# A change to a kernel

A Trainium2 kernel in raw Bass. Each change is traced through the code before it is run; then its result is given, and at the end why.

## The inputs

From the reference program:

~~~python
kernel_name = 'mk_seq_postln_d1_jaxref_r4_68da40'
~~~

The reference program's inputs, by name, type and shape:

~~~text
L0_attn_x: float32 [8, 2048, 256]
L0_attn_q_w: float32 [256, 256]
L0_attn_q_b: float32 [256]
L0_attn_k_w: float32 [256, 256]
L0_attn_k_b: float32 [256]
L0_attn_v_w: float32 [256, 256]
L0_attn_v_b: float32 [256]
L0_attn_conv_w: float32 [256, 1, 3]
L0_attn_conv_b: float32 [256]
L0_attn_out_w: float32 [256, 256]
L0_attn_out_b: float32 [256]
L0_ffn_ln_gamma: float32 [256]
L0_ffn_ln_beta: float32 [256]
L0_ffn_fc1_q: int32 [256, 1024]
L0_ffn_fc1_scales: float32 [2, 1024]
L0_ffn_fc1_bias: float32 [1024]
L0_ffn_fc2_q: int32 [1024, 256]
L0_ffn_fc2_scales: float32 [8, 256]
L0_ffn_fc2_bias: float32 [256]
~~~

## The kernel

This version passes the check below. Parts that the changes do not touch are left out, as marked.

~~~python
from contextlib import ExitStack
import concourse.bass as bass
from concourse import mybir
F32 = mybir.dt.float32
F32R = mybir.dt.float32r
I32 = mybir.dt.int32
ALU = mybir.AluOpType
ACT = mybir.ActivationFunctionType
AX = mybir.AxisListType
P = 128
B, N, C = 8, 2048, 256
H, D = 16, 16
NK = N // 2
F = 1024
QB = 512
NB = B * N // QB
BPB = N // QB
CC = C // P
FC = F // P
TT = QB // P
KB = QB // 2
KT = NK // P
G = 4
HG = H // G
KMAX = 3 * D
VC = 2 * D
# ... lines 27 to 30 left out
NCOLS = B1_C + FC
OB_R, B2_R, S1_R, S2_R = 0, C, 2 * C, 2 * C + CC * F
NROWS = S2_R + FC * C
def build_layer(nc, x, wq_t, wk_t, wv_t, wo_t, w1_q, w2_q, cols, rows, out):
    x_blk = x.rearrange("(n t p) c -> n p t c", t=TT, p=P)
    out_blk = out.rearrange("(n t p) c -> n p t c", t=TT, p=P)
    scratch = lambda name, shape: nc.dram_tensor(name, shape, F32, kind="Internal").ap()
    q_hi_d, q_lo_d = scratch("q_hi_d", [NB, C, QB]), scratch("q_lo_d", [NB, C, QB])
    k_hi_d, k_lo_d = scratch("k_hi_d", [B, C, NK]), scratch("k_lo_d", [B, C, NK])
    v_d = scratch("v_d", [B, NK, H * VC])
    o_d = scratch("o_d", [NB, H, VC, QB])
    rden_d = scratch("rden_d", [NB, H, QB])
    with ExitStack() as whole:
        keep = lambda name, shape, dt=F32: whole.enter_context(nc.sbuf_tensor(name, shape, dt))
        col = keep("col", [P, NCOLS])
        ident = keep("ident", [P, P])
        wo = keep("wo", [P, CC, C])
        w1_hi, w1_lo = keep("w1_hi", [P, CC, F], F32R), keep("w1_lo", [P, CC, F], F32R)
        w2_hi, w2_lo = keep("w2_hi", [P, FC, C], F32R), keep("w2_lo", [P, FC, C], F32R)
        b1, b1_half = keep("b1", [P, FC]), keep("b1_half", [P, FC])
        ob = keep("ob", [P, TT, C])
        b2_half = keep("b2_half", [P, TT, C])
        qb_scaled = keep("qb_scaled", [P, CC])
        minus_half = keep("minus_half", [P, TT])
        wq, wk, wv = (keep(n, [P, CC, C]) for n in ("wq", "wk", "wv"))
# ... lines 56 to 59 left out
def stage(nc):
    ctx = ExitStack()
    sb = lambda name, shape, dt=F32: ctx.enter_context(nc.sbuf_tensor(name, shape, dt))
    ps = lambda name, shape: ctx.enter_context(nc.psum_tensor(name, shape, F32))
    sem = lambda name: ctx.enter_context(nc.semaphore(name))
    return ctx, sb, ps, sem
def setup(nc, e):
    col, ident, wo, b1, b1_half, ob, b2_half = (e[k] for k in ("col", "ident", "wo", "b1", "b1_half", "ob", "b2_half"))
    w1_hi, w1_lo, w2_hi, w2_lo, qb_scaled, minus_half = (
        e[k] for k in ("w1_hi", "w1_lo", "w2_hi", "w2_lo", "qb_scaled", "minus_half"))
    ctx, sb, ps, sem = stage(nc)
    with ctx:
        row = sb("row", [1, NROWS])
        w1_int, w2_int = sb("w1_int", [P, CC, F], I32), sb("w2_int", [P, FC, C], I32)
        w1_f, w2_f = sb("w1_f", [P, CC, F]), sb("w2_f", [P, FC, C])
        w1_g = sb("w1_g", [P, CC, F])
        ones, half, quarter = sb("ones", [P, P]), sb("half", [1, P]), sb("quarter", [1, P])
        vb_wide = sb("vb_wide", [P, CC, P])
        scale_ps = [ps(f"scale_ps{i}", [P, 512]) for i in range(2)]
        ob_ps, b2_ps, b1_ps = ps("ob_ps", [P, C]), ps("b2_ps", [P, C]), ps("b1_ps", [P, FC])
        loaded, consts, masked = sem("loaded"), sem("consts"), sem("masked")
        scale_up, scale_used, dve_step = sem("scale_up"), sem("scale_used"), sem("dve_step")
        vb_up, w1_up, bias_up = sem("vb_up"), sem("w1_up"), sem("bias_up")
        loads = [(col[:, :], e["cols"]), (row[:, :], e["rows"]), (wo[:, :, :], e["wo_t"]),
# ... lines 84 to 86 left out
        NS = (CC * F + FC * C) // 512
# ... lines 88 to 99 left out
        def _(pool):
            pool.memset(ident[:, :], 0.0).then_inc(masked, 1)
            pool.memset(ones[:, :], 1.0).then_inc(consts, 1)
            pool.memset(half[:, :], 0.5).then_inc(consts, 1)
# ... lines 104 to 109 left out
        def _(pe):
# ... lines 111 to 119 left out
            for c in range(CC):
                pe.matmul(ob_ps[:, :], vb_wide[:, c, :], wo[:, c, :], start=c == 0, stop=False)
            pe.matmul(ob_ps[:, :], ones[0:1, :], row[:, OB_R:OB_R + C], start=False, stop=True).then_inc(bias_up, 1)
            pe.matmul(b2_ps[:, :], half[:, :], row[:, B2_R:B2_R + C], start=True, stop=True).then_inc(bias_up, 1)
            pe.wait_ge(w1_up, W1S)
            for f in range(FC):
                for c in range(CC):
                    last = pe.matmul(b1_ps[:, f:f + 1], w1_f[:, c, f * P:(f + 1) * P], col[:, BE_C + c:BE_C + c + 1],
                                     start=c == 0, stop=c == CC - 1)
            last.then_inc(bias_up, 1)
        @block.vector
        def _(dve):
            dve.wait_ge(consts, 4)
            dve.wait_ge(loaded, all_loaded)
            for c in range(CC):
                dve.tensor_scalar(vb_wide[:, c, :], ones[:, :], col[:, VB_C + c:VB_C + c + 1], None,
                                  ALU.mult).then_inc(vb_up, 1)
            dve.tensor_scalar(qb_scaled[:, :], col[:, QB_C:QB_C + CC], float(D) ** -0.5, None, ALU.mult)
            steps = 0
            for i in range(NS):
                dve.wait_ge(scale_up, i + 1)
                if i < W1S:
                    c, at = divmod(512 * i, F)
                    cut = (slice(None), c, slice(at, at + 512))
                    ints, full, hi, lo = w1_int[cut], w1_f[cut], w1_hi[cut], w1_lo[cut]
                    scales = scale_ps[i % 2][:, :]
                else:
                    k = 2 * (i - W1S)
                    cut = (slice(None), slice(k, k + 2), slice(None))
                    ints, full, hi, lo = w2_int[cut], w2_f[cut], w2_hi[cut], w2_lo[cut]
                    scales = scale_ps[i % 2][:, :].rearrange("p (a n) -> p a n", a=2)
                deq = dve.scalar_tensor_tensor(out=full, in0=ints, scalar=-128.0, in1=scales, op0=ALU.add, op1=ALU.mult)
                deq.then_inc(scale_used, 1)
                dve.wait_ge(scale_used, i + 1)
                if i < W1S:
                    dve.sem_inc(w1_up, 1)
                    g = w1_g[cut]
                    dve.tensor_scalar(g, full, col[:, GA_C + c:GA_C + c + 1], None, ALU.mult).then_inc(dve_step, 1)
# ... lines 158 to 163 left out
                dve.tensor_tensor(lo, full, hi.bitcast(F32), ALU.subtract)
            dve.wait_ge(bias_up, 3)
            for t in range(TT):
                dve.tensor_copy(ob[:, t, :], ob_ps[:, :])
                dve.tensor_copy(b2_half[:, t, :], b2_ps[:, :])
            dve.tensor_tensor(b1[:, :], b1_ps[:, :], col[:, B1_C:B1_C + FC], ALU.add).then_inc(dve_step, 1)
            dve.wait_ge(dve_step, steps + 1)
            dve.tensor_scalar(b1_half[:, :], b1[:, :], 0.5, None, ALU.mult)
def project(nc, e):
    x_blk, col, ident, wq, wk, wv, qb_scaled = (e[k] for k in ("x_blk", "col", "ident", "wq", "wk", "wv", "qb_scaled"))
    q_hi_d, q_lo_d, k_hi_d, k_lo_d, v_d = (e[k] for k in ("q_hi_d", "q_lo_d", "k_hi_d", "k_lo_d", "v_d"))
    ctx, sb, ps, sem = stage(nc)
    with ctx:
        two = range(2)
        x_in = [sb(f"x_in{i}", [P, TT, C]) for i in two]
        x_t = [sb(f"x_t{i}", [P, CC, QB + 1]) for i in two]
        conv = [sb(f"conv{i}", [P, CC, KB]) for i in two]
        acc = [sb(f"acc{i}", [P, CC, KB]) for i in two]
        q_f = [sb(f"q_f{i}", [P, CC, QB]) for i in two]
        q_hi = [sb(f"q_hi{i}", [P, CC, QB], F32R) for i in two]
        q_lo = [sb(f"q_lo{i}", [P, CC, QB], F32R) for i in two]
# ... lines 185 to 187 left out
        v_f = [sb(f"v_f{i}", [P, KB // P, H, VC]) for i in two]
        xt_ps = [ps(f"xt_ps{c}", [P, QB]) for c in range(CC)]
        q_ps = [ps(f"q_ps{c}", [P, QB]) for c in range(CC)]
        k_ps, v_ps = ps("k_ps", [P, CC, KB]), ps("v_ps", [P, KB // P, C])
        x_loaded = [sem(f"x_loaded{i}") for i in two]
        stored = [sem(f"stored{i}") for i in two]
        turned, xt_up, edge_up, acc_up, conv_up = (sem(n) for n in ("turned", "xt_up", "edge_up", "acc_up", "conv_up"))
        q_mm, k_mm, v_mm = sem("q_mm"), sem("k_mm"), sem("v_mm")
        q_up, k_up, v_up = sem("q_up"), sem("k_up"), sem("v_up")
        hi_up, lo_up, ones_up = sem("hi_up"), sem("lo_up"), sem("ones_up")
        begun = sem("sp_begun1")
# ... lines 199 to 201 left out
        def _(sp):
            def load(m, j):
                sp.wait_ge(turned, CC * (m + 1))
                sp.wait_ge(begun, 1)
                sp.dma_start(x_in[j % 2][:, :, :], x_blk[m]).then_inc(x_loaded[j % 2], 16)
            def store(b, j):
                m, i = BPB * b + j, j % 2
                sp.wait_ge(lo_up, 2 * m + 3)
                sp.wait_ge(begun, 1)
                sp.wait_ge(v_up, m + 2)
                sp.wait_ge(begun, 1)
                by_row = lambda a: a.rearrange("(c p) n -> p c n", p=P)
                sp.dma_start(by_row(q_hi_d[m]), q_hi[i][:, :, :].bitcast(F32)).then_inc(stored[i], 16)
                sp.dma_start(by_row(q_lo_d[m]), q_lo[i][:, :, :].bitcast(F32)).then_inc(stored[i], 16)
                keys = slice(j * KB, (j + 1) * KB)
                sp.dma_start(by_row(k_hi_d[b])[:, :, keys], k_hi[i][:, :, :].bitcast(F32)).then_inc(stored[i], 16)
                sp.dma_start(by_row(k_lo_d[b])[:, :, keys], k_lo[i][:, :, :].bitcast(F32)).then_inc(stored[i], 16)
                sp.dma_start(by_row(v_d[b][keys, :]), v_f[i][:, :, :, :].rearrange("p t h c -> p t (h c)"))\
                    .then_inc(stored[i], 16)
            sp.sem_inc(begun, 1)
            for given in (edge_up, q_mm, lo_up, conv_up, v_mm, k_up, v_up, *stored):
                sp.sem_inc(given, 1)
            sp.sem_inc(turned, CC * 2)
            load(0, 0)
            with sp.Fori(0, B - 1) as b:
                for j in range(BPB):
                    load(BPB * b + j + 1, j + 1)
                    store(b, j)
            for j in range(BPB):
                if j + 1 < BPB:
                    load(BPB * (B - 1) + j + 1, j + 1)
                store(B - 1, j)
            for i in two:
                sp.wait_ge(stored[i], 1 + ST * NB // 2)
        @block.tensor
        def _(pe):
            with pe.Fori(0, B) as b:
                for j in range(BPB):
                    m, i = BPB * b + j, j % 2
                    pe.wait_ge(x_loaded[i], 16 * (BPB // 2) * b + 16 * (j // 2 + 1))
                    for c in range(CC):
                        pe.wait_ge(xt_up, CC * m + c - CC + 1 + CC)
                        for t in range(TT):
                            last = pe.transpose(xt_ps[c][:, t * P:(t + 1) * P], x_in[i][:, t, c * P:(c + 1) * P],
                                                ident[:, :])
                        last.then_inc(turned, 1)
                    pe.wait_ge(xt_up, CC * m + 2 * CC)
                    for h in range(CC):
                        pe.wait_ge(q_up, CC * m + h + 1)
                        for c in range(CC):
                            last = pe.matmul(q_ps[h][:, :], wq[:, c, h * P:(h + 1) * P], x_t[i][:, c, 1:QB + 1],
                                             start=c == 0, stop=c == CC - 1)
                        last.then_inc(q_mm, 1)
                    pe.wait_ge(conv_up, 1 + CC * m + CC)
                    pe.wait_ge(k_up, 1 + CC * m)
                    for h in range(CC):
                        for c in range(CC):
                            last = pe.matmul(k_ps[:, h, :], wk[:, c, h * P:(h + 1) * P], conv[i][:, c, :],
                                             start=c == 0, stop=c == CC - 1)
                    last.then_inc(k_mm, 1)
                    pe.wait_ge(v_up, 1 + m)
                    for t in range(KB // P):
                        for c in range(CC):
                            last = pe.matmul(v_ps[:, t, :], conv[i][:, c, t * P:(t + 1) * P], wv[:, c, :],
                                             start=c == 0, stop=c == CC - 1)
                    last.then_inc(v_mm, 1)
        @block.scalar
        def _(act):
            act.sem_inc(xt_up, CC)
            act.sem_inc(q_up, CC)
            act.wait_ge(ones_up, 2)
            with act.Fori(0, B) as b:
                for j in range(BPB):
# ... lines 275 to 278 left out
                    for c in range(CC):
                        act.wait_ge(turned, CC * m + c + 1 + 2 * CC)
                        nc.scalar.activation(x_t[i][:, c, 1:QB + 1], xt_ps[c][:, :], ACT.Copy).then_inc(xt_up, 1)
                    act.wait_ge(lo_up, 1 + 2 * m)
                    for h in range(CC):
                        act.wait_ge(q_mm, 1 + CC * m + h + 1)
                        nc.scalar.activation(q_f[i][:, h, :], q_ps[h][:, :], ACT.Identity,
                                             bias=qb_scaled[:, h:h + 1], scale=float(D) ** -0.5).then_inc(q_up, 1)
                    act.wait_ge(k_mm, m + 1)
                    for h in range(CC):
                        nc.scalar.activation(k_f[i][:, h, :], k_ps[:, h, :], ACT.Identity,
                                             bias=col[:, KB_C + h:KB_C + h + 1]).then_inc(k_up, 1)
                    act.wait_ge(stored[i], 1 + before)
                    act.wait_ge(v_mm, 1 + m + 1)
                    nc.scalar.activation(v_f[i][:, :, :, 0:D], v_ps[:, :, :].rearrange("p t (h d) -> p t h d", h=H),
                                         ACT.Copy).then_inc(v_up, 1)
        @block.vector
        def _(dve):
            with dve.Fori(0, B) as b:
                for j in range(BPB):
# ... lines 299 to 303 left out
                    else:
                        dve.tensor_copy(x_t[i][:, :, 0:1], x_t[1 - i][:, :, QB:QB + 1]).then_inc(edge_up, 1)
# ... lines 306 to 309 left out
                    for c in range(CC):
                        dve.tensor_scalar(acc[0][:, c, :], x_t[i][:, c, 0:QB:2], w(c, 0), col[:, CB_C + c:CB_C + c + 1],
                                          ALU.mult, ALU.add).then_inc(acc_up, 1)
                    for c in range(CC):
                        dve.wait_ge(acc_up, 2 * CC * m + c + 1)
                        dve.scalar_tensor_tensor(out=acc[1][:, c, :], in0=x_t[i][:, c, 1:QB:2], scalar=w(c, 1),
                                                 in1=acc[0][:, c, :], op0=ALU.mult, op1=ALU.add).then_inc(acc_up, 1)
                    for c in range(CC):
                        dve.wait_ge(acc_up, 2 * CC * m + CC + c + 1)
                        dve.scalar_tensor_tensor(out=conv[i][:, c, :], in0=x_t[i][:, c, 2:QB + 1:2], scalar=w(c, 2),
                                                 in1=acc[1][:, c, :], op0=ALU.mult, op1=ALU.add).then_inc(conv_up, 1)
# ... lines 321 to 326 left out
        def _(pool):
            for i in two:
                pool.memset(v_f[i][:, :, :, :], 1.0).then_inc(ones_up, 1)
            with pool.Fori(0, B) as b:
                for j in range(BPB):
# ... lines 332 to 334 left out
                    pool.tensor_tensor(q_lo[i][:, :, :], q_f[i][:, :, :], q_hi[i][:, :, :].bitcast(F32),
                                       ALU.subtract).then_inc(lo_up, 1)
                    pool.wait_ge(hi_up, 2 * m + 2)
                    pool.tensor_tensor(k_lo[i][:, :, :], k_f[i][:, :, :], k_hi[i][:, :, :].bitcast(F32),
                                       ALU.subtract).then_inc(lo_up, 1)
def attention(nc, e):
    q_hi_d, q_lo_d, k_hi_d, k_lo_d, v_d, o_d, ident = (
        e[k] for k in ("q_hi_d", "q_lo_d", "k_hi_d", "k_lo_d", "v_d", "o_d", "ident"))
    ctx, sb, ps, sem = stage(nc)
    with ctx:
        two, groups = range(2), range(G)
        RING = 3
        q_s = [sb(f"q_s{g}", [P, HG, QB], F32R) for g in groups]
        k_s = [sb(f"k_s{g}", [P, 2, NK], F32R) for g in groups]
        v_s = [sb(f"v_s{g}", [P, KT, HG, VC]) for g in groups]
        probs = [sb(f"probs{i}", [P, HG, QB]) for i in two]
        half_max = [sb(f"half_max{i}", [P, TT * HG, 2]) for i in two]
        neg_max = [sb(f"neg_max{i}", [P, TT * HG]) for i in two]
        max_row = [sb(f"max_row{i}", [HG, QB], F32R) for i in two]
        o_sb = [sb(f"o_sb{i}", [P, QB]) for i in two]
        score_ps = [ps(f"score_ps{i}", [P, 2, QB]) for i in two]
        spare_ps = [ps(f"spare_ps{i}", [P, QB]) for i in range(RING)]
        pv_ps = ps("pv_ps", [P, QB])
        q_loaded = [sem(f"q_loaded{g}") for g in groups]
        kv_loaded = [sem(f"kv_loaded{g}") for g in groups]
        m_loaded = [sem(f"m_loaded{g}") for g in groups]
        o_stored = [sem(f"o_stored{i}") for i in two]
        first_mm, first_used, maxed, turned, row_up = (
            sem(n) for n in ("first_mm", "first_used", "maxed", "max_turned", "row_up"))
        scored, exped, pv_done, o_up, ones_up = (sem(n) for n in ("scored", "exped", "pv_done", "o_up", "k_ones_up"))
        begun = sem("sp_begun2")
# ... lines 366 to 368 left out
        def bank(s, u):
            return spare_ps[(4 * s + u + (s - TURN - 1 + KT) // KT) % RING]
        assert (4 * STEPS + G) % RING == 0
        block = ctx.enter_context(nc.Block())
        @block.sync
        def _(sp):
            def load_q(n, g):
                for h in half_rows:
                    for r, src in enumerate((q_hi_d, q_hi_d, q_lo_d)):
# ... lines 378 to 380 left out
            def load_kv(b, g):
                for h in half_rows:
                    for r, src in enumerate((k_hi_d, k_lo_d, k_hi_d)):
# ... lines 384 to 413 left out
            sp.sem_inc(begun, 1)
            for given in (*o_stored, *m_loaded, o_up, row_up):
                sp.sem_inc(given, 1)
# ... lines 417 to 423 left out
            with sp.Fori(0, B - 1) as b:
# ... lines 425 to 428 left out
            for i in two:
                sp.wait_ge(o_stored[i], 1 + OS * NB * G // 2)
# ... lines 431 to 435 left out
        def _(pe):
            def first(n, part, u):
                g, r = part // KT % G, part % KT
                n1 = n + part // STEPS
# ... lines 440 to 442 left out
                s = part - LEAD
                if s % KT == TURN + 1 and u == RING - 1 and s > TURN - KT:
                    pe.wait_ge(row_up, 1 + G * n + (s - TURN - 1 + KT) // KT + 1)
                else:
                    near = s % KT == TURN + 1 and u < RING - 1
                    pe.wait_ge(first_used, 4 * (STEPS * n + part) + u + 1 + near)
# ... lines 449 to 451 left out
            def turn_max(n, s, more):
                g = (s - TURN) // KT + 1
                pe.wait_ge(maxed, G * n + g + 1)
                pe.wait_ge(first_used, 4 * STEPS * n + (4 * (s + LEAD) + 2 if more else 4 * STEPS) + RING)
                for t in range(TT):
                    last = pe.transpose(bank(s, 4)[0:HG, t * P:(t + 1) * P], neg_max[g % 2][:, t * HG:(t + 1) * HG],
                                        ident[:, :])
                last.then_inc(turned, 1)
            def scores(n, s, a):
# ... lines 461 to 465 left out
                for h in half_rows:
                    last = pe.matmul(score_ps[a][:, h, :], k_s[g][:, a, t * P:(t + 1) * P],
                                     q_s[g][:, 2 * a + h, :], start=True, stop=True)
                last.then_inc(scored, 1)
            def weigh(n, s):
# ... lines 471 to 474 left out
                for h in range(HG):
                    last = pe.matmul(pv_ps[h * VC:(h + 1) * VC, :], v_s[g][:, t, h, :], probs[s % 2][:, h, :],
                                     start=t == 0, stop=t == KT - 1)
                last.then_inc(pv_done, 1)
            def one_block(n, more):
                for s in range(STEPS):
                    ahead = more or s + LEAD < STEPS
                    follow = more or s + 1 < STEPS
# ... lines 483 to 495 left out
                    if s % KT == TURN and (more or s + KT < STEPS):
                        turn_max(n, s, more or s + LEAD < STEPS)
            pe.sem_inc(first_used, RING)
            pe.sem_inc(exped, 2)
            for part in range(LEAD):
                for u in range(4):
                    first(0, part, u)
                if part - LEAD == TURN - KT:
                    turn_max(0, part - LEAD, True)
            scores(0, 0, 0)
            scores(0, 0, 1)
            with pe.Fori(0, NB - 1) as n:
                one_block(n, True)
            one_block(NB - 1, False)
        @block.scalar
        def _(act):
            def exps(n, s):
                n, s = (n + 1, 0) if s == STEPS else (n, s)
                k = STEPS * n + s
                for a in range(2):
                    if a == 0:
                        act.wait_ge(pv_done, k + 1)
                    act.wait_ge(scored, 2 * k + a + 1)
                    nc.scalar.activation(probs[s % 2][:, 2 * a:2 * a + 2, :], score_ps[a][:, :, :], ACT.Exp)\
                        .then_inc(exped, 1)
            def one_block(n, more):
                for s in range(STEPS):
                    if more or s + 1 < STEPS:
                        exps(n, s + 1)
                    if s % KT == KT - 1:
                        g = s // KT
                        act.wait_ge(o_stored[g % 2], 1 + OS * 2 * n + OS * (g // 2))
                        act.wait_ge(pv_done, STEPS * n + s + 1 + 2)
                        nc.scalar.activation(o_sb[g % 2][:, :], pv_ps[:, :], ACT.Copy).then_inc(o_up, 1)
            act.sem_inc(pv_done, 2)
            exps(0, 0)
            with act.Fori(0, NB - 1) as n:
                one_block(n, True)
            one_block(NB - 1, False)
        @block.vector
        def _(dve):
            def maxima(n, part):
                g, r = part // KT % G, part % KT
                t, a = r // 2, r % 2
                for u in range(4):
                    h, keys = u % 2, u // 2
                    i = 4 * (STEPS * n + part) + u
                    dve.wait_ge(first_mm, i + 1)
                    c = t * HG + 2 * a + h
                    dve.reduce_max(half_max[g % 2][:, c, keys:keys + 1], bank(part - LEAD, u)[:, :], AX.X)\
                        .then_inc(first_used, 1)
                if r == KT - 1:
                    dve.wait_ge(first_used, 4 * (STEPS * n + part + 1) + RING)
                    dve.tensor_reduce(neg_max[g % 2][:, :], half_max[g % 2][:, :, :], AX.X, ALU.max, negate=True)\
                        .then_inc(maxed, 1)
            def rows(n, s):
                g = (s - TURN) // KT + 1
                n, g = (n + 1, 0) if g == G else (n, g)
                slot, full = (g - 2, n + 1) if g >= 2 else (g + 2, n)
                dve.wait_ge(m_loaded[slot], 1 + ML * full)
                dve.wait_ge(turned, G * n + g + 1)
                dve.tensor_copy(max_row[g % 2][:, :], bank(s, 4)[0:HG, :]).then_inc(row_up, 1)
            def one_block(n, more):
                for s in range(STEPS):
                    if more or s + LEAD < STEPS:
                        maxima(n, s + LEAD)
                    if s % KT == TURN and (more or s + KT < STEPS):
                        rows(n, s)
            for g in groups:
                dve.memset(k_s[g][2 * KMAX:P, :, :].bitcast(F32), 1.0).then_inc(ones_up, 1)
            for part in range(LEAD):
                maxima(0, part)
                if part - LEAD == TURN - KT:
                    rows(0, part - LEAD)
            with dve.Fori(0, NB - 1) as n:
                one_block(n, True)
            one_block(NB - 1, False)
def finish(nc, e):
    x_blk, out_blk, o_d, rden_d, ident, wo = (e[k] for k in ("x_blk", "out_blk", "o_d", "rden_d", "ident", "wo"))
    w1_hi, w1_lo, w2_hi, w2_lo, b1, b1_half, ob, b2_half, minus_half = (
        e[k] for k in ("w1_hi", "w1_lo", "w2_hi", "w2_lo", "b1", "b1_half", "ob", "b2_half", "minus_half"))
    ctx, sb, ps, sem = stage(nc)
# ... lines 578 to 600 stand in the diff
        rstd = [sb(f"rstd{i}", [P, TT]) for i in range(3)]
        proj_ps = [ps(f"proj_ps{i}", [P, 2, C]) for i in two]
# ... lines 603 to 612 stand in the diff
        x1_up, x1b_up, hid_up, ht_mm, hhi_up, hlo_up = (
            sem(n) for n in ("x1_up", "x1b_up", "hid_up", "ht_mm", "hhi_up", "hlo_up"))
        fc1_mm, pre_up, act_up, ahi_up, alo_up, fc2_mm, r3_up, y_up = (
            sem(n) for n in ("fc1_mm", "pre_up", "act_up", "ahi_up", "alo_up", "fc2_mm", "r3_up", "y_up"))
# ... lines 617 to 631 stand in the diff
                sp.dma_start(x_in[j][:, :, :], x_blk[n]).then_inc(in_loaded[j], 16)
                for c in range(CC):
                    heads = slice(c * P // D, (c + 1) * P // D)
# ... lines 635 to 679 stand in the diff
            def turn_hidden(n):
                pe.wait_ge(hid_up, TT * n + TT)
                pe.wait_ge(hlo_up, 1 + CC * n)
                for c in range(CC):
# ... lines 684 to 724 stand in the diff
                act.wait_ge(fc1_mm, 1 + FC * n)
# ... lines 726 to 745 stand in the diff
                for t in range(TT):
                    dve.bn_stats(stats[k][:, t, :], src[:, t, :]).then_inc(st[k], 1)
                dve.drain()
                for t in range(TT):
                    dve.bn_aggr(mv[k][:, t, :], stats[k][:, t, :]).then_inc(st[k], 1)
                dve.wait_ge(st[k], SN * n + 2 * TT)
                dve.tensor_scalar(var_e[k][:, :], mv[k][:, :, 1], EPS, None, ALU.add).then_inc(st[k], 1)
            def normalise(n, k, src, dst, up):
                dve.wait_ge(pw[k], n + 1)
# ... lines 755 to 839 stand in the diff
    import numpy as np
    import concourse.bacc as bacc
    from concourse.bass_utils import run_bass_kernel_spmd
    def by_channel(v):
        return np.asarray(v).reshape(-1, P).T
    conv_w = np.asarray(L0_attn_conv_w).reshape(CC, P, 3).transpose(1, 0, 2).reshape(P, 3 * CC)
    cols = np.concatenate([by_channel(v) for v in (L0_attn_q_b, L0_attn_k_b, L0_attn_v_b, L0_attn_conv_b,
                                                   L0_ffn_ln_gamma, L0_ffn_ln_beta)]
                          + [conv_w, by_channel(L0_ffn_fc1_bias)], axis=1)
    rows = np.concatenate([np.asarray(v).reshape(1, -1) for v in (L0_attn_out_b, L0_ffn_fc2_bias, L0_ffn_fc1_scales,
                                                                  L0_ffn_fc2_scales)], axis=1)
    arrays = {
        "x": np.asarray(L0_attn_x).reshape(B * N, C),
        "wq_t": np.asarray(L0_attn_q_w).T, "wk_t": np.asarray(L0_attn_k_w).T,
        "wv_t": np.asarray(L0_attn_v_w).T, "wo_t": np.asarray(L0_attn_out_w).T,
        "w1_q": np.asarray(L0_ffn_fc1_q), "w2_q": np.asarray(L0_ffn_fc2_q),
        "cols": cols, "rows": rows,
    }
    arrays = {k: np.ascontiguousarray(v) for k, v in arrays.items()}
    nc = bacc.Bacc("TRN2", target_bir_lowering=False, num_devices=1)
    args = {k: nc.dram_tensor(k + "_in", v.shape, mybir.dt.from_np(v.dtype), kind="ExternalInput").ap()
            for k, v in arrays.items()}
    out = nc.dram_tensor("y_out_d", (B * N, C), F32, kind="ExternalOutput").ap()
    build_layer(nc, out=out, **args)
    r = run_bass_kernel_spmd(nc, [{k + "_in": v for k, v in arrays.items()}], core_ids=[0])
    return r.results[0]["y_out_d"].reshape(B, N, C)
~~~

## The check

Each version is built for the chip and then run in the instruction-level simulator with its race detector on. The run must end, and the outputs must be finite and agree with the reference within bounds. A version can fail by a data race, a semaphore race, a deadlock, NaN or inf, wrong values, a read of memory that it has not written, or a refusal by the build. The simulator fills memory that was never written with NaN and refuses most reads of bytes that still belong to an earlier tile.

## Change 1, to the kernel above

~~~diff
--- before.py
+++ after.py
@@ -578,23 +578,21 @@
     with ctx:
         two = range(2)
         RING = 4
+        UNROLL = 4
         x_in = [sb(f"x_res{i}", [P, TT, C]) for i in two]
         num = [sb(f"num{i}", [P, CC, QB]) for i in two]
         rden = [sb(f"rden{i}", [P, CC, QB]) for i in two]
-        DEN = NB * H // P
-        dens, rdens = sb("dens", [P, DEN, QB]), sb("rdens", [P, DEN, QB])
-        attn = [sb(f"attn{i}", [P, CC, QB]) for i in two]
-        x_ob = sb("x_ob", [P, TT, C])
-        r1 = sb("r1", [P, TT, C])
-        x1 = [sb(f"x1_{i}", [P, TT, C]) for i in two]
-        x1_b2 = [sb(f"x1_b2_{i}", [P, TT, C]) for i in two]
-        hid = sb("hid", [P, TT, C])
+        r1, x1, hid, r3 = (sb(name, [P, TT, C]) for name in ("r1", "x1", "hid", "r3"))
+        x1_b2 = [sb(f"x1_b2_{i}", [P, TT, C]) for i in range(UNROLL)]
         h_hi, h_lo = sb("h_hi", [P, CC, QB], F32R), sb("h_lo", [P, CC, QB], F32R)
         tanh, y = [sb(f"tanh{i}", [P, QB]) for i in two], [sb(f"y{i}", [P, QB]) for i in two]
         act_f = [sb(f"act_f{i}", [P, QB]) for i in range(RING)]
-        a_hi, a_lo = sb("a_hi", [P, FC, QB], F32R), sb("a_lo", [P, FC, QB], F32R)
-        r3 = sb("r3", [P, TT, C])
+        a_hi = [sb(f"a_hi{i}", [P, FC, QB], F32R) for i in two]
+        a_lo = [sb(f"a_lo{i}", [P, FC, QB], F32R) for i in two]
         y_out = [sb(f"y_out{i}", [P, TT, C]) for i in two]
+        DEN = NB * H // P
+        half_of = lambda tiles, k: tiles[k // 2][:, (k % 2) * TT // 2:(k % 2 + 1) * TT // 2, :].rearrange("p t c -> p (t c)")
+        dens, rdens = [half_of(x1_b2[2:4], k) for k in range(DEN)], [half_of(y_out, k) for k in range(DEN)]
         stats = [sb(f"stats{i}", [P, TT, 6]) for i in range(3)]
         mv = [sb(f"mv{i}", [P, TT, 2]) for i in range(3)]
         var_e = [sb(f"var_e{i}", [P, TT]) for i in range(3)]
@@ -603,10 +601,10 @@
         ht_ps = [ps(f"ht_ps{c}", [P, QB]) for c in range(CC)]
         fc1_ps = [ps(f"fc1_ps{i}", [P, QB]) for i in two]
         fc2_ps = [ps(f"fc2_ps{i}", [P, 2, C]) for i in two]
+        den_loaded = [sem(f"den_loaded{k}") for k in range(DEN)]
+        rden_stored = [sem(f"rden_stored{k}") for k in range(DEN)]
         in_loaded = [sem(f"in_loaded{i}") for i in two]
         out_stored = [sem(f"out_stored{i}") for i in two]
-        den_loaded = [sem(f"den_loaded{k}") for k in range(DEN)]
-        rden_stored = [sem(f"rden_stored{k}") for k in range(DEN)]
         rden_up, attn_up, xob_up, proj_mm, r1_up = (sem(n) for n in ("rden_up", "attn_up", "xob_up", "proj_mm", "r1_up"))
         st = [sem(f"st{i}") for i in range(3)]
         pw = [sem(f"pw{i}") for i in range(3)]
@@ -617,15 +615,26 @@
         sp_begun = sem("sp_begun3")
         LD = (1 + 2 * CC) * 16
         SN = 2 * TT + 1
+        FIRST, LAST = -2, NB + 1
+        TURNS = (NB - 4) // UNROLL
         block = ctx.enter_context(nc.Block())
-        def loop(eng, body):
-            with eng.Fori(0, NB // 2 - 1) as i:
-                for j in two:
-                    body(2 * i + j, i, j, True)
-            body(NB - 2, NB // 2 - 1, 0, True)
-            body(NB - 1, NB // 2 - 1, 1, False)
-        def after(i, j):
-            return (i, 1) if j == 0 else (i + 1, 0)
+        class Round:
+            def __init__(self, i, k):
+                self.i, self.k, self.n = i, k, UNROLL * i + 2 + k
+            def has(self, d):
+                return not isinstance(self.i, int) or 0 <= self.n + d < NB
+            def buf(self, d, count=2):
+                return (2 + self.k + d) % count
+            def pair(self, d):
+                return 2 * self.i + (2 + self.k + d) // 2
+        def rounds(eng, body):
+            for n in range(FIRST, 2):
+                body(Round(0, n - 2))
+            with eng.Fori(0, TURNS) as i:
+                for k in range(UNROLL):
+                    body(Round(i, k))
+            for n in range(2 + UNROLL * TURNS, LAST + 1):
+                body(Round(TURNS, n - 2 - UNROLL * TURNS))
         @block.sync
         def _(sp):
             def load(n, j):
@@ -635,45 +644,44 @@
                     sp.dma_start(num[j][:, c, :], o_d[n][heads, 0:D, :]).then_inc(in_loaded[j], 16)
                     each_row = rden_d[n][heads, :].unsqueeze(1).to_broadcast([P // D, D, QB])
                     sp.dma_start(rden[j][:, c, :], each_row).then_inc(in_loaded[j], 16)
-            def store(n, j):
-                sp.wait_ge(y_up, TT * n + TT)
-                sp.wait_ge(sp_begun, 1)
-                sp.dma_start(out_blk[n], y_out[j][:, :, :]).then_inc(out_stored[j], 16)
+            def body(r):
+                n = r.n
+                if r.has(0) and r.has(2):
+                    sp.wait_ge(r1_up, 2 * n + 3)
+                    sp.wait_ge(sp_begun, 1)
+                    load(n + 2, r.buf(2))
+                if r.has(-2):
+                    sp.wait_ge(y_up, TT * n - TT)
+                    sp.wait_ge(sp_begun, 1)
+                    sp.dma_start(out_blk[n - 2], y_out[r.buf(-2)][:, :, :]).then_inc(out_stored[r.buf(-2)], 16)
             sp.sem_inc(sp_begun, 1)
-            for given in (fc1_mm, attn_up, ht_mm, *out_stored, hlo_up, r1_up, r3_up, proj_mm):
+            for given in (fc1_mm, ht_mm, *out_stored, hlo_up, r1_up, r3_up, x1b_up):
                 sp.sem_inc(given, 1)
+            sp.sem_inc(fc2_mm, 3)
             all_dens = o_d.rearrange("n h c t -> (n h) c t")[:, D, :]
             all_rdens = rden_d.rearrange("n h t -> (n h) t")
             for k in range(DEN):
-                sp.dma_start(dens[:, k, :], all_dens[k * P:(k + 1) * P, :]).then_inc(den_loaded[k], 16)
+                sp.dma_start(dens[k], all_dens[k * P:(k + 1) * P, :]).then_inc(den_loaded[k], 16)
             for k in range(DEN):
                 sp.wait_ge(rden_up, k + 1)
-                sp.dma_start(all_rdens[k * P:(k + 1) * P, :], rdens[:, k, :]).then_inc(rden_stored[k], 16)
+                sp.dma_start(all_rdens[k * P:(k + 1) * P, :], rdens[k]).then_inc(rden_stored[k], 16)
                 if k == 0:
                     sp.wait_ge(rden_stored[0], 16)
                     for j in two:
                         load(j, j)
             for k in range(1, DEN):
                 sp.wait_ge(rden_stored[k], 16)
-            with sp.Fori(0, NB // 2 - 1) as i:
-                for j in two:
-                    n = 2 * i + j
-                    sp.wait_ge(xob_up, n + 1)
-                    sp.wait_ge(sp_begun, 1)
-                    load(n + 2, j)
-                    store(n, j)
-            for j in two:
-                store(NB - 2 + j, j)
+            rounds(sp, body)
             for j in two:
                 sp.wait_ge(out_stored[j], 1 + 16 * NB // 2)
         @block.tensor
         def _(pe):
             def project_out(n, j):
-                pe.wait_ge(attn_up, 1 + n + 1)
+                pe.wait_ge(attn_up, n + 1)
                 pe.wait_ge(r1_up, 1 + 2 * n)
                 for t in range(TT):
                     for c in range(CC):
-                        last = pe.matmul(proj_ps[t // 2][:, t % 2, :], attn[j][:, c, t * P:(t + 1) * P], wo[:, c, :],
+                        last = pe.matmul(proj_ps[t // 2][:, t % 2, :], num[j][:, c, t * P:(t + 1) * P], wo[:, c, :],
                                          start=c == 0, stop=c == CC - 1)
                     if t % 2:
                         last.then_inc(proj_mm, 1)
@@ -684,41 +692,41 @@
                     for t in range(TT):
                         last = pe.transpose(ht_ps[c][:, t * P:(t + 1) * P], hid[:, t, c * P:(c + 1) * P], ident[:, :])
                     last.then_inc(ht_mm, 1)
-            def fc1(n, tiles):
-                if tiles[0] == 0:
+            def fc1(n, f):
+                if f == 0:
                     pe.wait_ge(hlo_up, 1 + CC * n + CC)
-                for f in tiles:
-                    pe.wait_ge(pre_up, FC * 2 * n + 2 * f + 2)
-                    cut = slice(f * P, (f + 1) * P)
-                    pairs = [(w, h, c) for c in range(CC) for w, h in ((w1_hi, h_hi), (w1_lo, h_hi), (w1_hi, h_lo))]
-                    for i, (w, h, c) in enumerate(pairs):
-                        last = pe.matmul(fc1_ps[f % 2][:, :], w[:, c, cut], h[:, c, :], start=i == 0,
-                                         stop=i == len(pairs) - 1)
-                    last.then_inc(fc1_mm, 1)
-            def fc2(n, tiles):
-                if tiles[0] == 0:
+                pe.wait_ge(pre_up, FC * 2 * n + 2 * f + 2)
+                cut = slice(f * P, (f + 1) * P)
+                pairs = [(w, h, c) for c in range(CC) for w, h in ((w1_hi, h_hi), (w1_lo, h_hi), (w1_hi, h_lo))]
+                for i, (w, h, c) in enumerate(pairs):
+                    last = pe.matmul(fc1_ps[f % 2][:, :], w[:, c, cut], h[:, c, :], start=i == 0,
+                                     stop=i == len(pairs) - 1)
+                last.then_inc(fc1_mm, 1)
+            def fc2(n, j, part):
+                if part == 0:
                     pe.wait_ge(alo_up, FC * n + FC + RING)
                     pe.wait_ge(r3_up, 1 + 2 * n)
-                for t in tiles:
-                    cut = slice(t * P, (t + 1) * P)
-                    for f in range(FC):
-                        for i, (a, w) in enumerate(((a_hi, w2_hi), (a_hi, w2_lo), (a_lo, w2_hi))):
-                            last = pe.matmul(fc2_ps[t // 2][:, t % 2, :], a[:, f, cut], w[:, f, :],
-                                             start=f == 0 and i == 0, stop=f == FC - 1 and i == 2)
-                    if t % 2:
-                        last.then_inc(fc2_mm, 1)
-            def body(n, i, j, more):
-                fc1(n, range(FC // 2))
-                if more:
-                    project_out(n + 1, 1 - j)
-                fc1(n, range(FC // 2, FC))
-                fc2(n, range(TT - 1))
-                if more:
-                    turn_hidden(n + 1)
-                fc2(n, range(TT - 1, TT))
-            project_out(0, 0)
-            turn_hidden(0)
-            loop(pe, body)
+                t, half = part // 2, part % 2
+                cut = slice(t * P, (t + 1) * P)
+                for f in range(half * FC // 2, (half + 1) * FC // 2):
+                    for i, (a, w) in enumerate(((a_hi, w2_hi), (a_hi, w2_lo), (a_lo, w2_hi))):
+                        last = pe.matmul(fc2_ps[t // 2][:, t % 2, :], a[j][:, f, cut], w[:, f, :],
+                                         start=f == 0 and i == 0, stop=f == FC - 1 and i == 2)
+                if part % 4 == 3:
+                    last.then_inc(fc2_mm, 1)
+            def body(r):
+                n = r.n
+                for f in range(FC):
+                    if r.has(0):
+                        fc1(n, f)
+                    if f == 0 and r.has(1):
+                        project_out(n + 1, r.buf(1))
+                    if f == FC - 1 and r.has(1):
+                        turn_hidden(n + 1)
+                    if r.has(-1):
+                        for part in {FC - 2: (), FC - 1: (FC - 2, FC - 1)}.get(f, (f,)):
+                            fc2(n - 1, r.buf(-1), part)
+            rounds(pe, body)
         @block.scalar
         def _(act):
             def hidden_hi(n):
@@ -726,20 +734,21 @@
                 for c in range(CC):
                     act.wait_ge(ht_mm, 1 + CC * n + c + 1)
                     nc.scalar.activation(h_hi[:, c, :], ht_ps[c][:, :], ACT.Copy).then_inc(hhi_up, 1)
-            def body(n, i, j, more):
-                for f in range(FC):
-                    act.wait_ge(act_up, FC * n + f + 1)
-                    act.wait_ge(fc1_mm, 1 + FC * n + f + 1)
-                    nc.scalar.activation(tanh[f % 2][:, :], fc1_ps[f % 2][:, :], ACT.Tanh,
-                                         bias=b1_half[:, f:f + 1], scale=0.5).then_inc(pre_up, 1)
-                    nc.scalar.activation(y[f % 2][:, :], fc1_ps[f % 2][:, :], ACT.Identity,
-                                         bias=b1[:, f:f + 1]).then_inc(pre_up, 1)
-                if more:
+            def body(r):
+                n = r.n
+                if r.has(0):
+                    for f in range(FC):
+                        act.wait_ge(act_up, FC * n + f + 1)
+                        act.wait_ge(fc1_mm, 1 + FC * n + f + 1)
+                        nc.scalar.activation(tanh[f % 2][:, :], fc1_ps[f % 2][:, :], ACT.Tanh,
+                                             bias=b1_half[:, f:f + 1], scale=0.5).then_inc(pre_up, 1)
+                        nc.scalar.activation(y[f % 2][:, :], fc1_ps[f % 2][:, :], ACT.Identity,
+                                             bias=b1[:, f:f + 1]).then_inc(pre_up, 1)
+                if r.has(1):
                     hidden_hi(n + 1)
             act.sem_inc(pre_up, 4)
             act.sem_inc(act_up, 2)
-            hidden_hi(0)
-            loop(act, body)
+            rounds(act, body)
         @block.vector
         def _(dve):
             def statistics(n, k, src):
@@ -755,85 +764,108 @@
                 for t in range(TT):
                     dve.tensor_scalar(dst[:, t, :], src[:, t, :], mv[k][:, t, 0:1], rstd[k][:, t:t + 1],
                                       ALU.subtract, ALU.mult).then_inc(up, 1)
-            def before_ffn(n, j):
+            def residual_1(n, j):
                 dve.wait_ge(xob_up, n + 1)
                 for a in two:
-                    dve.wait_ge(proj_mm, 1 + 2 * n + a + 1)
-                    dve.tensor_tensor(r1[:, 2 * a:2 * a + 2, :], proj_ps[a][:, :, :], x_ob[:, 2 * a:2 * a + 2, :],
+                    dve.wait_ge(proj_mm, 2 * n + a + 1)
+                    dve.tensor_tensor(r1[:, 2 * a:2 * a + 2, :], proj_ps[a][:, :, :], x_in[j][:, 2 * a:2 * a + 2, :],
                                       ALU.add).then_inc(r1_up, 1)
-                dve.wait_ge(r1_up, 1 + 2 * n + 2)
-                statistics(n, 0, r1)
-                normalise(n, 0, r1, x1[j], x1_up)
-                dve.wait_ge(x1_up, TT * n + TT)
-                statistics(n, 1, x1[j])
-                dve.wait_ge(ht_mm, 1 + CC * n)
-                normalise(n, 1, x1[j], hid, hid_up)
+            def residual_3(n, slot):
+                dve.wait_ge(x1b_up, 1 + n + 1)
+                for a in two:
+                    dve.wait_ge(fc2_mm, 2 * n + a + 1 + 3)
+                    dve.tensor_tensor(r3[:, 2 * a:2 * a + 2, :], fc2_ps[a][:, :, :],
+                                      x1_b2[slot][:, 2 * a:2 * a + 2, :], ALU.add).then_inc(r3_up, 1)
+            def hidden_lo(n):
                 for c in range(CC):
                     dve.wait_ge(hhi_up, CC * n + c + 1)
                     dve.tensor_tensor(h_lo[:, c, :], ht_ps[c][:, :], h_hi[:, c, :].bitcast(F32), ALU.subtract)\
                         .then_inc(hlo_up, 1)
-            def last_norm(n, half, j):
-                dve.wait_ge(x1b_up, n + 1)
-                for a in two:
-                    dve.wait_ge(fc2_mm, 2 * n + a + 1)
-                    dve.tensor_tensor(r3[:, 2 * a:2 * a + 2, :], fc2_ps[a][:, :, :],
-                                      x1_b2[j][:, 2 * a:2 * a + 2, :], ALU.add).then_inc(r3_up, 1)
-                dve.wait_ge(r3_up, 1 + 2 * n + 2)
-                statistics(n, 2, r3)
-                dve.wait_ge(out_stored[j], 1 + 16 * half)
-                normalise(n, 2, r3, y_out[j], y_up)
-            def upper(n, f):
+            def activate(n, j, f):
+                dve.wait_ge(alo_up, FC * n + f + 1)
+                dve.wait_ge(pre_up, FC * 2 * n + 2 * f + 2 + 4)
+                dve.scalar_tensor_tensor(out=act_f[f % RING][:, :], in0=tanh[f % 2][:, :], scalar=1.0,
+                                         in1=y[f % 2][:, :], op0=ALU.add, op1=ALU.mult).then_inc(act_up, 1)
+                if f == 0:
+                    dve.wait_ge(fc2_mm, 2 * n + 1)
                 dve.wait_ge(act_up, FC * n + f + 3)
-                dve.tensor_copy(a_hi[:, f, :], act_f[f % RING][:, :]).then_inc(ahi_up, 1)
-            def body(n, i, j, more):
-                half, other = after(i, j)
-                for f in range(FC):
-                    dve.wait_ge(alo_up, FC * n + f + 1)
-                    dve.wait_ge(pre_up, FC * 2 * n + 2 * f + 2 + 4)
-                    dve.scalar_tensor_tensor(out=act_f[f % RING][:, :], in0=tanh[f % 2][:, :], scalar=1.0,
-                                             in1=y[f % 2][:, :], op0=ALU.add, op1=ALU.mult).then_inc(act_up, 1)
-                    if f:
-                        upper(n, f - 1)
-                upper(n, FC - 1)
-                if more:
-                    before_ffn(n + 1, other)
-                last_norm(n, i, j)
-            dve.sem_inc(alo_up, RING)
+                dve.tensor_copy(a_hi[j][:, f, :], act_f[f % RING][:, :]).then_inc(ahi_up, 1)
+            def body(r):
+                n = r.n
+                tile = (lambda f: activate(n, r.buf(0), f)) if r.has(0) else (lambda f: None)
+                if r.has(-2):
+                    residual_3(n - 2, r.buf(-2, UNROLL))
+                tile(0)
+                if r.has(-2):
+                    dve.wait_ge(r3_up, 2 * n - 1)
+                    statistics(n - 2, 2, r3)
+                tile(1)
+                if r.has(1):
+                    residual_1(n + 1, r.buf(1))
+                if r.has(-2):
+                    dve.wait_ge(out_stored[r.buf(-2)], 1 + 16 * r.pair(-2))
+                    normalise(n - 2, 2, r3, y_out[r.buf(-2)], y_up)
+                tile(2)
+                if r.has(1):
+                    dve.wait_ge(r1_up, 2 * n + 5)
+                    statistics(n + 1, 0, r1)
+                tile(3)
+                if r.has(1):
+                    dve.wait_ge(x1b_up, 1 + n + 1)
+                    normalise(n + 1, 0, r1, x1, x1_up)
+                tile(4)
+                if r.has(1):
+                    dve.wait_ge(x1_up, TT * n + 2 * TT)
+                    statistics(n + 1, 1, x1)
+                tile(5)
+                if r.has(1):
+                    dve.wait_ge(ht_mm, 1 + CC * n + CC)
+                    normalise(n + 1, 1, x1, hid, hid_up)
+                tile(6)
+                if r.has(1):
+                    hidden_lo(n + 1)
+                tile(7)
             for k in range(DEN):
                 dve.wait_ge(den_loaded[k], 16)
-                dve.reciprocal(rdens[:, k, :], dens[:, k, :]).then_inc(rden_up, 1)
-            before_ffn(0, 0)
-            loop(dve, body)
+                dve.reciprocal(rdens[k], dens[k]).then_inc(rden_up, 1)
+            rounds(dve, body)
         @block.gpsimd
         def _(pool):
             def root(n, k):
                 pool.wait_ge(st[k], SN * (n + 1))
                 pool.tensor_tensor(rstd[k][:, :], var_e[k][:, :], minus_half[:, :], ALU.pow).then_inc(pw[k], 1)
-            def inputs(n, half, j):
-                pool.wait_ge(proj_mm, 1 + 2 * n)
-                pool.wait_ge(in_loaded[j], LD * (half + 1))
-                pool.tensor_tensor(attn[j][:, :, :], num[j][:, :, :], rden[j][:, :, :], ALU.mult).then_inc(attn_up, 1)
-                pool.wait_ge(r1_up, 1 + 2 * n)
-                pool.tensor_tensor(x_ob[:, :, :], x_in[j][:, :, :], ob[:, :, :], ALU.add).then_inc(xob_up, 1)
-            def norms(n, j):
-                root(n, 0)
-                root(n, 1)
-                pool.wait_ge(x1_up, TT * n + TT)
-                pool.tensor_tensor(x1_b2[j][:, :, :], x1[j][:, :, :], b2_half[:, :, :], ALU.add).then_inc(x1b_up, 1)
-            def body(n, i, j, more):
-                half, other = after(i, j)
-                if more:
-                    inputs(n + 1, half, other)
-                for f in range(FC):
-                    pool.wait_ge(ahi_up, FC * n + f + 1)
-                    pool.tensor_tensor(a_lo[:, f, :], act_f[f % RING][:, :], a_hi[:, f, :].bitcast(F32), ALU.subtract)\
-                        .then_inc(alo_up, 1)
-                if more:
-                    norms(n + 1, other)
-                root(n, 2)
-            inputs(0, 0, 0)
-            norms(0, 0)
-            loop(pool, body)
+            def lower(n, j, f):
+                pool.wait_ge(ahi_up, FC * n + f + 1)
+                pool.tensor_tensor(a_lo[j][:, f, :], act_f[f % RING][:, :], a_hi[j][:, f, :].bitcast(F32), ALU.subtract)\
+                    .then_inc(alo_up, 1)
+            def body(r):
+                n = r.n
+                tile = (lambda f: lower(n, r.buf(0), f)) if r.has(0) else (lambda f: None)
+                tile(0)
+                if r.has(-2):
+                    root(n - 2, 2)
+                tile(1)
+                if r.has(2):
+                    j = r.buf(2)
+                    pool.wait_ge(in_loaded[j], LD * (r.pair(2) + 1))
+                    pool.tensor_tensor(num[j][:, :, :], num[j][:, :, :], rden[j][:, :, :], ALU.mult).then_inc(attn_up, 1)
+                tile(2)
+                if r.has(1):
+                    root(n + 1, 0)
+                tile(3)
+                if r.has(2):
+                    pool.tensor_tensor(x_in[j][:, :, :], x_in[j][:, :, :], ob[:, :, :], ALU.add).then_inc(xob_up, 1)
+                tile(4)
+                if r.has(1):
+                    root(n + 1, 1)
+                tile(5)
+                if r.has(1):
+                    pool.wait_ge(x1_up, TT * n + 2 * TT)
+                    pool.tensor_tensor(x1_b2[r.buf(1, UNROLL)][:, :, :], x1[:, :, :], b2_half[:, :, :], ALU.add)\
+                        .then_inc(x1b_up, 1)
+                tile(6)
+                tile(7)
+            rounds(pool, body)
 def kernel(L0_attn_x, L0_attn_q_w, L0_attn_q_b, L0_attn_k_w, L0_attn_k_b, L0_attn_v_w, L0_attn_v_b, L0_attn_conv_w,
            L0_attn_conv_b, L0_attn_out_w, L0_attn_out_b, L0_ffn_ln_gamma, L0_ffn_ln_beta, L0_ffn_fc1_q,
            L0_ffn_fc1_scales, L0_ffn_fc1_bias, L0_ffn_fc2_q, L0_ffn_fc2_scales, L0_ffn_fc2_bias):
~~~

### Trace

**Step 1, hunks in order.**
- Buffers: `UNROLL = 4`. `attn`, `x_ob` and the wide `dens`/`rdens` go. `x1` becomes single, `x1_b2` has four slots, `a_hi`/`a_lo` are doubled. `dens` becomes views of `x1_b2[2:4]`, `rdens` views of `y_out`.
- The order in which `den_loaded`/`rden_stored` are created moves.
- `loop`/`after` become `Round`/`rounds`, with skewed stages n-2 to n+2.
- SP: new waits for load and store. The list of given semaphores changes: `attn_up` and `proj_mm` leave, `x1b_up` enters, `fc2_mm` gets 3.
- PE: `project_out` reads `num[j]`. `fc1` goes per tile and `fc2` in half-row parts, interleaved.
- ACT: the same work under `rounds`; the prologue `hidden_hi(0)` goes.
- DVE: stages split between eight `tile(f)` calls; the line `dve.sem_inc(alo_up, RING)` is removed.
- Pool: in-place `num` and `x_in`, and roots interleaved with `lower`.

**Step 2, round arithmetic.** NB = 8·2048/512 = 32 and TURNS = 28/4 = 7. The prologue runs n = -2..1 with k = n-2 and i = 0, so `UNROLL * i + 2 + k` = n. The hardware loop covers 2..5 at i = 0, 14..17 at i = 3 and 26..29 at i = 6. The tail has n = 30..33 with i = 7, k = 0..3, and 28+2+k = n. `buf(d)` is (n+d) mod 2 because 4i is even, and `pair(d)` is floor((n+d)/2). Inside the loop `has` is always true, and n+d stays within 0..31. The indexing is right.

**Step 3, space.** The printed kept tensors are about 104+512+2048+32768+64+8192+24+6144 = 49,856 bytes per partition. The finish stage: `x_in`, `num`, `rden` 24,576; `r1,x1,hid,r3` 16,384; `x1_b2` 16,384; `h` 8,192; `tanh`,`y` 8,192; `act_f` 8,192; `a_hi`,`a_lo` 65,536; `y_out` 8,192; small tiles under 600. That is about 156,200, so roughly 206,100 in all against about 208 KiB. It fits on the printed lines; kept tensors on omitted lines 56 to 59 are unseen. PSUM stays at 2+2+2+2 = 8 banks.

**Step 4, the aliased `dens` and `rdens`.** `(k % 2) * TT // 2` gives 0 or 2, so each view is [P, 512] and the four are disjoint. Can `normalise` overwrite `y_out[0]` in round 2 while an `rdens` store still reads it? Its wait on `out_stored[0]` ≥ 1 is met by the initial grant and orders nothing. Earlier on the same DVE stream, however, `residual_1(2)` waits `xob_up` ≥ 3. That needs load 2, which SP issues in round 0 after `sp.wait_ge(rden_stored[k], 16)` for every k. The chain orders it. `x1_b2[2]`, first written by Pool in round 1, waits `x1_up` ≥ 12, which comes after the same `residual_1(2)`. SP had waited `rden_up` for every k by then, so the reciprocals' reads are over.

**Step 5, rounds -2 and -1.** Round -2: Pool waits `in_loaded[0]` ≥ LD, multiplies `num[0]` (`attn_up` = 1), and adds into `x_in[0]` (`xob_up` = 1). PE in round -1 runs `project_out(0)` with `attn_up` ≥ 1 and `r1_up` ≥ 1, the latter granted. DVE in round -1: `residual_1(0)` needs `xob_up` ≥ 1 and `proj_mm` 1, then 2; both come. `r1_up` reaches 3, which is 2·(-1)+5. `x1b_up` ≥ 1 is granted. `x1_up` ≥ 4 follows. `ht_mm` ≥ 1 is granted. Pool supplies `pw[0]` and `pw[1]` from `root`. PE's `turn_hidden(0)` waits `hid_up` ≥ 4 and `hlo_up` ≥ 1; ACT's `hidden_hi(0)` waits `fc1_mm` ≥ 1; DVE's `hidden_lo(0)` raises `hlo_up` to 3. Nothing stops here.

**Step 6, round 0, first tile.** PE `fc1(0, 0)` waits `hlo_up` ≥ 3 and `pre_up` ≥ 2 (4 granted by ACT), so it runs and `fc1_mm` = 2. ACT waits `act_up` ≥ 1 (2 granted) and `fc1_mm` ≥ 2, and raises `pre_up` to 6. DVE `activate(0, 0, 0)` begins with `dve.wait_ge(alo_up, FC * n + f + 1)`, which is `alo_up` ≥ 1.

Who can have raised `alo_up` by then? In the old code `dve.sem_inc(alo_up, RING)` put it at 4. The new lines need a replacement. SP grants `(fc1_mm, ht_mm, *out_stored, hlo_up, r1_up, r3_up, x1b_up)` and 3 to `fc2_mm`. ACT grants `pre_up` and `act_up`. The DVE preamble now has only the reciprocals. Pool and PE grant nothing. The finish body is fully covered by the hunks plus the printed lines between them, so no unseen line there can hold the grant.

The only increment left is Pool's `.then_inc(alo_up, 1)` in `lower`. `lower(0, 0, 0)` first waits `ahi_up` ≥ 1. `ahi_up` is raised only by DVE's `dve.tensor_copy(a_hi[j][:, f, :], ...)`, which stands after the `alo_up` wait in the same `activate`. The cycle is closed: DVE needs `alo_up` 1, Pool needs `ahi_up` 1, and both stand at 0.

**Step 7, can the missing grant be deliberate?** The constants would then differ. `fc2` still waits `alo_up` ≥ FC·n + FC + RING, 12 for n = 0, while Pool gives 8 in a block. `act_f[f % RING]` reuse also needs the offset of 4: with 4 granted, tile 4 waits for 5, the first Pool read of slot 0. Both counts assume the grant. The wait applies on every schedule, since DVE and Pool each take their own stream in order.

**Step 8, the remaining places.** `activate` at f = 0 waits `fc2_mm` ≥ 2n+1, which with 3 granted means `fc2(n-2)` done, the last reader of `a_hi[j]`. `residual_3(0)` waits 4 and 5, reached by parts 3 and 7. Load n+2 into `x_in`/`num` waits `r1_up` ≥ 2n+3, after both `residual_1(n)` halves, which waited for `proj_mm`. The in-place Pool operations are SBUF only. These close.

**Step 9, weighing.** Before round 0 the traced accesses are ordered and the counts meet. The first tile of round 0 then leaves DVE on `alo_up` ≥ 1 and Pool on `ahi_up` ≥ 1 with neither reachable. SP, PE and ACT should stop behind them. This is certain on every schedule, so the forecast is that the run does not end.

Verdict before the run: it deadlocks (chance of passing: 3 in 100).

### Result

The version deadlocked.

~~~text
DeadlockException: Deadlock detected!
simulate(): machine quiescent with 52 timeline(s) still parked — deadlock:
  core 0 I-5555: parked on SemWait { wait: SyncWait { sync_type: semaphore, id: 169, ant_name: Some("r1_up"), wait_mode: sem_ge_imm, wait_value: Some(5), wait_reg: None }, receive_overhead_ns: 0 }
  core 0 I-5828: parked on SemWait { wait: SyncWait { sync_type: semaphore, id: 183, ant_name: Some("pre_up"), wait_mode: sem_ge_imm, wait_value: Some(10), wait_reg: None }, receive_overhead_ns: 29 }
~~~

## Trying a fix

Step 6 found this: `alo_up` lost its grant of `RING`. `pre_up` at 10 is PE's `fc1(0, 4)`, stuck at 8 because `activate(0, 0, 0)` never raises `act_up`; `r1_up` at 5 is SP's round 1, needing `residual_1(1)`. The DVE preamble must supply 4 again.

~~~diff
--- before.py
+++ after.py
@@ -829,4 +829,5 @@
                 dve.wait_ge(den_loaded[k], 16)
                 dve.reciprocal(rdens[k], dens[k]).then_inc(rden_up, 1)
+            dve.sem_inc(alo_up, RING)
             rounds(dve, body)
         @block.gpsimd
~~~

With 4 granted, tiles 0 to 3 start, tile 4 waits for 5, Pool's first read of `act_f[0]`, and `fc2(0)` waits for 12, which is 4 plus 8. Pool's increments follow DVE's through `ahi_up`, so the grant races with none. No space is added. The remaining risk is a second fault in rounds 0 to 33 that the early stop hid; the printed waits of the skewed stages close on recount. Chance of passing: 88 in 100.

The patched version failed with a data race.

~~~text
RaceCondition: Single-core race (core 0)
WRITE(r3) without proper synchronization with prior op READ(r3) which is DVE instruction #6623, but this WRITE is only synchronized with DVE instructions through #6622.
Prior Instruction I-8917 : DVE TensorScalarPtr wait:S[pw2]>=31 out=[dt.float32@y_out0_set:[[1024, 128], [1, 256]]] in=[dt.float32@r3_set:[[1024, 128], [1, 256]], dt.float32@mv2_set:[[8, 128], [1, 1]], dt.float32@rstd2_set:[[4, 128], [1, 1]]] op0=AluOpType.subtract reverse0=False op1=AluOpType.mult reverse1=False apply_transpose=False is_tensor_scalar_addr=False is_scalar_tensor_tensor=False is_tensor_tensor_scan=False negate_second_output=False  update:S[y_up]++1
[cut]
~~~

### A second try, on top of the first

The first cause was right and the deadlock is gone; this race was hidden behind it. The reader, with `pw2` at 31, is `normalise(30, 2, ...)` into `y_out0`, in round 32. The writer of `r3` is likely `residual_3(31)` in round 33; the message is cut before naming it. Up to round 31 later tiles wait on `act_up` counts that DVE raised after `normalise`, which covers its reads. Rounds 32 and 33 have no tile, so the latest DVE work known complete is the `var_e` write behind `pw2`. The change set it off by skewing the stages: the old last norms had other work between them. `residual_3(n)` must wait until block n-1 has raised `y_up` to `TT * n`. Inside the helper every round is covered, and the next `bn_aggr` into `mv[2]` too.

~~~diff
--- before.py
+++ after.py
@@ -772,4 +772,5 @@
                                       ALU.add).then_inc(r1_up, 1)
             def residual_3(n, slot):
+                dve.wait_ge(y_up, TT * n)
                 dve.wait_ge(x1b_up, 1 + n + 1)
                 for a in two:
~~~

`y_up` has no grant and gets `TT` increments a block, all from DVE, so 124 at n = 31 means the reads of block 30 are complete. The wait asks only for earlier work of the same stream, so it cannot stop, and at n = 0 it asks for 0. The other reused tiles, `r1`, `x1`, `hid`, `h_lo`, are ordered by `x1_up`, `x1b_up` or `hhi_up`. What remains is a fault in the last round or in the values. Chance of passing: 91 in 100.

The patched version passed the check.

The run confirms both lines: the count of 4 ends the deadlock, and the `y_up` wait clears the race on `r3`, though it was not run on a chip. The patch cures both faults and keeps the skewed stages. It gives up only the overlap of `residual_3(31)` with the end of `normalise(30, 2, ...)`, since the waits of the tiles already order the earlier rounds; a wait before `residual_3` in `body` would do too. The first try's "close on recount" was false: round 33 lacked an order on `r3`.

## Why change 1 failed

Two rules decide the case, and both come from the code and the runs. A wait is met only by increments that can be reached; before the change, `dve.sem_inc(alo_up, RING)` let the first four tiles start before Pool had answered any.

The second rule is that program order on DVE alone does not order a write after an earlier read: a wait must cover the reader's own increment or that of a later compute instruction of its engine, directly or through another engine's increment, or a drain must stand between the two. The check asks for this of DVE's own instructions as well. In the old loop all eight tiles of a block stood between two calls of `last_norm`, and their `act_up` waits gave that order for `r3`.

A chip would hang on the missing grant too (not run), since each engine runs its own instruction stream and the engines synchronize only through semaphores, as the Trainium skill's architecture page describes.

The trace in hindsight. The forecast of a deadlock was right. Step 6 decided it by asking who raises `alo_up` before the first `activate`, and step 7 showed that the waiting constants still assume the grant, which the restored line confirms. Step 8, which calls its list the remaining places, did not look at the reuse of the single `r3` in the tail, where `has(0)` turns the tiles off; the second run showed that race. Step 9 named no waits for SP and PE, and the first message supplies them. Step 3 rested in part on left-out lines 56 to 59; that the build got as far as simulation settles the space doubt.

To carry over. When a loop is restructured and its preamble rewritten, list each initial `sem_inc` that was removed, and check for every one that either a new grant replaces it or the wait constants were lowered to match. Then trace the prologue and tail rounds as well, because a stage that is skipped there takes its waits with it, and a reused tile may have depended on them.
